# A change to a kernel

A Trainium2 kernel in raw Bass. Each change is traced through the code before it is run; then its result is given, and at the end why.

## The inputs

From the reference program:

~~~python
kernel_name = 'mk_adaln_d1_jaxref_r8_3dc76e'
~~~

The reference program's inputs, by name, type and shape:

~~~text
L0_attn_x: float32 [4, 512, 128]
L0_attn_Wq: float32 [128, 128]
L0_attn_bq: float32 [128]
L0_attn_Wk: float32 [128, 128]
L0_attn_bk: float32 [128]
L0_attn_Wv: float32 [128, 128]
L0_attn_bv: float32 [128]
L0_ffn_ln_w: float32 [128]
L0_ffn_ln_b: float32 [128]
L0_ffn_router_w: float32 [128, 8]
L0_ffn_gate_w: float32 [8, 128, 256]
L0_ffn_up_w: float32 [8, 128, 256]
L0_ffn_down_w: float32 [8, 256, 128]
L0_ffn_sh_gate: float32 [128, 256]
L0_ffn_sh_up: float32 [128, 256]
L0_ffn_sh_down: float32 [256, 128]
L0_c: float32 [4, 128]
L0_wmod: float32 [128, 768]
~~~

## The kernel

This version passes the check below. Parts that the changes do not touch are left out, as marked.

~~~python
from contextlib import ExitStack
import concourse.bass as bass
from concourse import mybir
F32 = mybir.dt.float32
BF16 = mybir.dt.bfloat16
F32R = mybir.dt.float32r
I32 = mybir.dt.int32
ALU = mybir.AluOpType
ACT = mybir.ActivationFunctionType
AX_X = mybir.AxisListType.X
P = 128
B = 4
L = 512
H = 128
T = L // P
NT = B * T
E = 8
I = 256
IC = I // P
NS = NT + E - 1
ZW = 2 * H + 2
REGION = B * L + P
SPARE = E + NS - NT
EPS = 1e-5
LOWEST = -3.3895313892515355e38
RSQRT_MAGIC = float(0x5F3759DF)
ROUND_P = 1.5 * (1 << 23) * P
class Steps:
    def __init__(self, eng, sem):
        self.eng, self.sem, self.count = eng, sem, 0
    def then(self, instruction):
        instruction.then_inc(self.sem, 1)
        self.count += 1
    def done(self):
        self.eng.wait_ge(self.sem, self.count)
    def chain(self, instruction):
        self.then(instruction)
        self.done()
def adaln_block(nc, x, vecs, bv, wmod, wqkv, router_w, w_gu, w_down, sh_gu, sh_down, out):
    regions = nc.dram_tensor("regions", [E * REGION + (SPARE - E) * P, ZW], F32).ap()
    mod_dram = nc.dram_tensor("mod_dram", [B, 5 * H], F32).ap()
    ctx = ExitStack()
    with ctx:
        def sb(name, shape, dt=F32):
            return ctx.enter_context(nc.sbuf_tensor(name, shape, dt))
        def bank(name):
            return ctx.enter_context(nc.psum_tensor(name, [P, 512], F32))
        def sem(name):
            return ctx.enter_context(nc.semaphore(name))
        xs = sb("xs", [P, NT, H])
# ... lines 51 to 56 left out
        w_gu_hi = sb("w_gu_hi", [P, E * 2 * I], F32R)
        w_gu_lo = sb("w_gu_lo", [P, E * 2 * I], F32R)
# ... lines 59 to 76 left out
        cols = sb("cols", [P, 8])
# ... lines 78 to 106 left out
        st2 = sb("st2", [P, NT, 6])
        mv2 = sb("mv2", [P, NT, 2])
# ... lines 109 to 132 left out
        rank_of = sb("rank_of", [P, NT, E])
# ... lines 134 to 144 left out
        slot_exp_i = sb("slot_exp_i", [P, NS], I32)
        slot_row_i = sb("slot_row_i", [P, NS], I32)
        sh_silu = sb("sh_silu", [P, 2, L])
        sh_hid = sb("sh_hid", [P, 4, L])
        xsT = sb("xsT", [P, 2, P])
        xs_hi = sb("xs_hi", [P, 2, P], F32R)
        xs_lo = sb("xs_lo", [P, 2, P], F32R)
        sl_hidT = sb("sl_hidT", [P, 2, IC, P])
        y_sl = w_gu_sb[:, 0:NS * H].rearrange("p (s h) -> p s h", s=NS)
        sl_silu = w_gu_sb[:, NS * H:NS * H + 2 * I].rearrange("p (k i) -> p k i", k=2)
        sl_hid = w_gu_sb[:, NS * H + 2 * I:NS * H + 4 * I].rearrange("p (k i) -> p k i", k=2)
        S = [bank("S0"), bank("S1")]
        PT = [bank("PT0"), bank("PT1")]
        O = [bank("O0"), bank("O1")]
        M = [bank("M0"), bank("M1")]
# ... lines 160 to 162 left out
        ld_gu, ld_down = sem("ld_gu"), sem("ld_down")
# ... lines 164 to 175 left out
        pT_up, pT_done, o_up, x1_done = sem("pT_up"), sem("pT_done"), sem("o_up"), sem("x1_done")
        xres_done, inv_done = sem("xres_done"), sem("inv_done")
        st2_done, mv2_done, h2u_done, h2_done = sem("st2_done"), sem("mv2_done"), sem("h2u_done"), sem("h2_done")
        st3_done, mv3_done, z_done, w_done = sem("st3_done"), sem("mv3_done"), sem("z_done"), sem("w_done")
        gh2_done, xb_done = sem("gh2_done"), sem("xb_done")
        zT_up, xfT_done, xf_split, lg_up, lg_done = sem("zT_up"), sem("xfT_done"), sem("xf_split"), sem("lg_up"), sem("lg_done")
        xf_hi_done, w_hi_done, w_lo_done, sh_hi_done, sh_lo_done = (sem(n) for n in ("xf_hi_done", "w_hi_done", "w_lo_done", "sh_hi_done", "sh_lo_done"))
        top_done, tanh_done, hot_done, seen_done = sem("top_done"), sem("tanh_done"), sem("hot_done"), sem("seen_done")
        total_done, rank_up, rank_read, place_done = sem("total_done"), sem("rank_up"), sem("rank_read"), sem("place_done")
        placed, padded, dummy_stored = sem("placed"), sem("padded"), sem("dummy_stored")
        behind_done, sexp_done, srow_done = sem("behind_done"), sem("sexp_done"), sem("srow_done")
        shg_up, shu_up, shsilu_done, shhid_done = sem("shg_up"), sem("shu_up"), sem("shsilu_done"), sem("shhid_done")
        shd_up, base_done, base_stored = sem("shd_up"), sem("base_done"), sem("base_stored")
        slot_in_sem = [sem(f"slot_in{s}") for s in range(NS)]
        xs_up, xs_done, xhi_done, xlo_done = sem("xs_up"), sem("xs_done"), sem("xhi_done"), sem("xlo_done")
        gu_up, ss_done, sh_done = sem("gu_up"), sem("ss_done"), sem("sh_done")
# ... lines 192 to 196 left out
        WARM = (4, 5, 4, 3, 0)
        CONSTS = 13
        WC = E * 2 * I // B
        SH_BANKS = [M, S, PT, S, PT, S, PT, S]
        def tiles(buf, b):
            return buf[:, T * b:T * b + T]
        def over(ap, shape):
            return ap.broadcast_to(shape)
        block = ctx.enter_context(nc.Block())
        @block.sync
        def _(sp):
            sp.dma_start(vec_rows[:, :], vecs).then_inc(ld_vec, 16)
            sp.dma_start(tiles(xs, 0), x_v[0]).then_inc(ld_x[0], 16)
            sp.dma_start(wmod_sb[:, :], wmod).then_inc(ld_wmod, 16)
            sp.dma_start(wqkv_sb[:, :, :], wqkv).then_inc(ld_wqkv, 16)
            sp.dma_start(bv_rows[:, :], bv.partition_broadcast(B)).then_inc(ld_bv, 16)
            for b in range(1, B):
                sp.dma_start(tiles(xs, b), x_v[b]).then_inc(ld_x[b], 16)
            sp.dma_start(router_sb[:, :], router_w).then_inc(ld_router, 16)
            sp.dma_start(sh_gu_sb[:, :], sh_gu).then_inc(ld_sh_gu, 16)
# ... lines 217 to 230 left out
            def store_base(b):
                sp.wait_ge(base_done, b + 1)
                sp.dma_start(out_v[b], tiles(xs, b)).then_inc(base_stored, 16)
# ... lines 234 to 253 left out
        def _(pool):
            def hot(buf, fill):
                pool.affine_select(out=buf[:, :], in_=buf[:, :], pattern=[[-1, P]], base=0, channel_multiplier=1,
                                   compare_op=ALU.not_equal, fill=fill).then_inc(c_done, 1)
            def ramp(buf, pattern, base=0, channel=0):
                pool.iota(buf, pattern=pattern, base=base, channel_multiplier=channel,
                          allow_small_or_imprecise_dtypes=True).then_inc(c_done, 1)
# ... lines 261 to 284 left out
            def residual(b):
                pool.wait_ge(norm_done, T * (b + 1))
                pool.wait_ge(bc_in[b], 16)
                pool.tensor_tensor(tiles(xs, b), tiles(xs, b), over(bc[:, b, 4:5, :], [P, T, H]),
                                   ALU.add).then_inc(xres_done, 1)
            def gates(b):
                pool.wait_ge(bc_in[b], 16)
                pool.tensor_tensor(sh_down_gb[:, b], sh_down_sb[:, :, :], over(bc[:, b, 1:2, :], [P, IC, H]),
                                   ALU.mult).then_inc(shd_done, 1)
                pool.tensor_copy(tiles(zw, b)[:, :, H + 1:2 * H + 1], over(bc[:, b, 1:2, :], [P, T, H])).then_inc(gate_copied, 1)
            def base_rows(b):
                pool.wait_ge(h2_done, T * (b + 1))
                if b >= 1:
                    pool.wait_ge(xb_done, b)
                pool.tensor_tensor(gh2[:, :, :], h2[:, :, :], over(bc[:, b, 1:2, :], [P, T, H]), ALU.mult).then_inc(gh2_done, 1)
                pool.wait_ge(gh2_done, b + 1)
                pool.tensor_tensor(tiles(xs, b), gh2[:, :, :], tiles(xs, b), ALU.add).then_inc(xb_done, 1)
            def split_rows(b):
                pool.wait_ge(xf_hi_done, b + 1)
                pool.tensor_tensor(xf_lo[:, b, :], xfT[:, :], xf_hi[:, b, :].bitcast(F32), ALU.subtract).then_inc(xf_split, 1)
            def split_weights(b):
                c = slice(WC * b, WC * (b + 1))
                pool.wait_ge(w_hi_done, b + 1)
                pool.tensor_tensor(w_gu_lo[:, c], w_gu_sb[:, c], w_gu_hi[:, c].bitcast(F32), ALU.subtract).then_inc(w_lo_done, 1)
            def place_rows(b):
                pool.wait_ge(place_done, b + 1)
                pool.wait_ge(w_done, b + 1)
                for n in range(T * b, T * b + T):
                    pool.indirect_dma_start(out=regions, out_offset=bass.IndirectOffsetOnAxis(ap=place[:, n:n + 1], axis=0),
                                            in_=zw[:, n, :], in_offset=None).then_inc(placed, 16)
            residual(0)
            pool.wait_ge(ld_sh_down, 16)
            gates(0)
            for b in range(B):
# ... lines 319 to 324 left out
                if b >= 1:
                    base_rows(b - 1)
                    split_rows(b - 1)
                split_weights(b)
                if b >= 2:
                    place_rows(b - 2)
            base_rows(B - 1)
            place_rows(B - 2)
            split_rows(B - 1)
            place_rows(B - 1)
            pool.wait_ge(base_stored, 16 * B)
            pool.wait_ge(dummy_stored, 16)
            for s in range(NS):
                pool.wait_ge(y_done, s + 1)
# ... lines 339 to 341 left out
        def _(act):
            def norm1(b):
                act.wait_ge(r1_done, 1 if b == 0 else 2)
                if b >= 1:
                    act.wait_ge(nT_up, b)
                for t in range(T):
                    n = T * b + t
                    act.activation(normed[:, t, :], xs[:, n, :], ACT.Identity, bias=nmr1[:, n:n + 1],
                                   scale=r1[:, n:n + 1]).then_inc(norm_done, 1)
            def h_rows(b):
                act.wait_ge(nT_up, b + 1)
                act.activation(hT[:, :], M[0][:, :], ACT.Identity, bias=shift_a[:, b:b + 1],
                               scale=scale_a[:, b:b + 1]).then_inc(hT_done, 1)
            def q_rows(b):
                act.wait_ge(q_up, b + 1)
                act.activation(qT[:, :], M[1][:, :], ACT.Identity, bias=bq_h[:, 0:1], scale=1.0 / H).then_inc(qT_done, 1)
            def k_rows(b):
                act.wait_ge(k_up, b + 1)
                act.activation(kT[:, :], M[0][:, :], ACT.Identity, bias=cols[:, 1:2]).then_inc(kT_done, 1)
            def v_rows(b):
                act.wait_ge(v_up, b + 1)
                act.activation(v_sb[:, b % 2], M[1][:, :].rearrange("p (t h) -> p t h", t=T), ACT.Copy).then_inc(v_done, 1)
            def exps(n):
                act.wait_ge(max_done, n + 1)
                if n >= 2:
                    act.wait_ge(pT_up, n - 1)
                act.activation(probs[:, n % 2, :], S[n % 2][:, :], ACT.Exp, bias=neg_max[:, n:n + 1],
                               accum_out=prob_sum[:, n:n + 1]).then_inc(p_done, 1)
            def probs_T(n):
                act.wait_ge(pT_up, n + 1)
                if n >= 2:
                    act.wait_ge(o_up, n - 1)
                act.activation(probsT[:, n % 2, :], PT[n % 2][:, :], ACT.Copy).then_inc(pT_done, 1)
            def xf_rows(b):
                act.wait_ge(zT_up, b + 1)
                if b >= 1:
                    act.wait_ge(lg_up, b)
                    act.wait_ge(xf_split, b)
                act.activation(xfT[:, :], M[0][:, :], ACT.Identity, bias=cols[:, 3:4], scale=cols[:, 2:3]).then_inc(xfT_done, 1)
                act.wait_ge(xfT_done, b + 1)
                act.activation(xf_hi[:, b, :], xfT[:, :], ACT.Copy).then_inc(xf_hi_done, 1)
            def weights_hi(b):
                c = slice(WC * b, WC * (b + 1))
                act.activation(w_gu_hi[:, c], w_gu_sb[:, c], ACT.Copy).then_inc(w_hi_done, 1)
            def shared_silu(k):
                act.wait_ge(shg_up, k + 1)
                if k >= 2:
                    act.wait_ge(shhid_done, k - 1)
                act.activation(sh_silu[:, k % 2, :], SH_BANKS[k][0][:, :], ACT.Silu).then_inc(shsilu_done, 1)
            def score_tanh(b):
                act.wait_ge(top_done, b + 1)
                act.activation(tiles(tanh_top, b), tiles(top, b), ACT.Tanh, scale=0.5).then_inc(tanh_done, 1)
            act.wait_ge(cols_done, 1)
            act.activation(silu_c[:, :], cols[:, 4:8], ACT.Silu).then_inc(silu_done, 1)
            act.wait_ge(cols_done, 2)
            norm1(0)
            act.wait_ge(modc_done, 2)
            h_rows(0)
            q_rows(0)
            k_rows(0)
            exps(0)
            v_rows(0)
            exps(1)
            norm1(1)
            for b in range(B):
                n = T * b
                nxt = b + 1 < B
                probs_T(n)
                if nxt and b >= 1:
                    norm1(b + 1)
                if b >= 2:
                    score_tanh(b - 2)
                exps(n + 2)
                probs_T(n + 1)
                if nxt:
                    h_rows(b + 1)
                exps(n + 3)
                probs_T(n + 2)
                if nxt:
                    q_rows(b + 1)
                    k_rows(b + 1)
# ... lines 423 to 429 left out
                if b == 0:
                    act.wait_ge(ld_sh_gu, 16)
                    act.activation(sh_gu_hi[:, :], sh_gu_sb[:, :], ACT.Copy).then_inc(sh_hi_done, 1)
                    act.wait_ge(ld_gu, 16)
                if b >= 1:
                    xf_rows(b - 1)
                if nxt:
                    exps(n + T)
                weights_hi(b)
                if nxt:
                    exps(n + T + 1)
            shared_silu(2)
            score_tanh(B - 2)
            shared_silu(3)
            xf_rows(B - 1)
            shared_silu(4)
            score_tanh(B - 1)
            for k in range(5, 2 * B):
                shared_silu(k)
            act.wait_ge(w_lo_done, B)
            for s in range(NS + 2):
                if s < NS:
                    act.wait_ge(xs_up, s + 1)
                    if s >= 2:
                        act.wait_ge(xlo_done, s - 1)
                    act.activation(xsT[:, s % 2, :], M[s % 2][:, 0:P], ACT.Identity, bias=cols[:, 3:4],
                                   scale=cols[:, 2:3]).then_inc(xs_done, 1)
                if 1 <= s <= NS:
                    k = s - 1
                    act.wait_ge(gu_up, k + 1)
                    if k >= 2:
                        act.wait_ge(sh_done, k - 1)
# ... lines 462 to 471 left out
        def _(dve):
            small = Steps(dve, dve_step)
            routing = Steps(dve, route_step)
            def rsqrt(v, t, r, mv, lo, hi, done=None, between=()):
                v, t, r = v[:, lo:hi], t[:, lo:hi], r[:, lo:hi]
                q = root_q[:, lo:hi]
                between = list(between)
                def other():
                    if between:
                        between.pop(0)()
                small.then(dve.tensor_scalar(v, mv[:, lo:hi, 1], EPS, None, ALU.add))
                other()
                small.done()
                small.then(dve.tensor_scalar(r.bitcast(I32), v.bitcast(I32), -0.5, RSQRT_MAGIC, ALU.mult, ALU.add))
                other()
                small.done()
                small.then(dve.tensor_tensor(t, r, r, ALU.mult))
                other()
                small.done()
                small.then(dve.scalar_tensor_tensor(out=t, in0=t, scalar=-0.5, in1=v, op0=ALU.mult, op1=ALU.mult))
                other()
                small.done()
                small.then(dve.scalar_tensor_tensor(out=r, in0=t, scalar=1.5, in1=r, op0=ALU.add, op1=ALU.mult))
                other()
                small.done()
                small.then(dve.tensor_tensor(t, r, r, ALU.mult))
                small.then(dve.tensor_scalar(q, r, 0.375, None, ALU.mult))
                other()
                small.done()
                small.then(dve.tensor_tensor(t, t, v, ALU.mult))
                other()
                small.done()
                small.then(dve.scalar_tensor_tensor(out=t, in0=t, scalar=-10.0 / 3.0, in1=t, op0=ALU.add, op1=ALU.mult))
                other()
                small.done()
                small.then(dve.scalar_tensor_tensor(out=r, in0=t, scalar=5.0, in1=q, op0=ALU.add, op1=ALU.mult))
                while between:
                    other()
                small.done()
            def norm1_stats(lo, hi, k, between=()):
                for n in range(lo, hi):
                    dve.bn_stats(st1[:, n, :], xs[:, n, :]).then_inc(st1_done, 1)
                for n in range(lo, hi):
                    dve.wait_ge(st1_done, n + 1)
                    dve.bn_aggr(mv1[:, n, :], st1[:, n, :]).then_inc(mv1_done, 1)
                dve.wait_ge(mv1_done, hi)
                rsqrt(v1, t1, r1, mv1, lo, hi, between=between)
                dve.scalar_tensor_tensor(out=nmr1[:, lo:hi], in0=mv1[:, lo:hi, 0], scalar=-1.0, in1=r1[:, lo:hi],
                                         op0=ALU.mult, op1=ALU.mult).then_inc(r1_done, 1)
            def score_max(n):
                dve.wait_ge(s_up, n + 1)
                dve.tensor_reduce(neg_max[:, n:n + 1], S[n % 2][:, :], AX_X, ALU.max, negate=True).then_inc(max_done, 1)
            def invert_sum(n):
                dve.wait_ge(p_done, n + 1)
                dve.reciprocal(prob_inv[:, n:n + 1], prob_sum[:, n:n + 1]).then_inc(inv_done, 1)
            def attention_out(n):
                dve.wait_ge(inv_done, n + 1)
                dve.wait_ge(xres_done, n // T + 1)
                dve.wait_ge(o_up, n + 1)
                dve.scalar_tensor_tensor(out=xs[:, n, :], in0=O[n % 2][:, 0:H], scalar=prob_inv[:, n:n + 1],
                                         in1=xs[:, n, :], op0=ALU.mult, op1=ALU.add).then_inc(x1_done, 1)
            def norm2_stats(b):
                for n in range(T * b, T * b + T):
                    dve.wait_ge(x1_done, n + 1)
                    dve.bn_stats(st2[:, n, :], xs[:, n, :]).then_inc(st2_done, 1)
                for n in range(T * b, T * b + T):
                    dve.wait_ge(st2_done, n + 1)
                    dve.bn_aggr(mv2[:, n, :], st2[:, n, :]).then_inc(mv2_done, 1)
                dve.wait_ge(mv2_done, T * (b + 1))
            def norm2_centre(n):
                b, t = n // T, n % T
                dve.scalar_tensor_tensor(out=h2u[:, t, :], in0=xs[:, n, :], scalar=mv2[:, n, 0:1], in1=bc[:, b, 3, :],
                                         op0=ALU.subtract, op1=ALU.mult).then_inc(h2u_done, 1)
            def norm2(b, between=()):
                lo, hi = T * b, T * b + T
                norm2_stats(b)
                if b >= 1:
                    dve.wait_ge(h2_done, lo)
                rsqrt(v2, t2, r2, mv2, lo, hi,
                      between=[lambda n=n: norm2_centre(n) for n in range(lo, hi)] + list(between))
                if b >= 1:
                    dve.wait_ge(gh2_done, b)
                for n in range(lo, hi):
                    dve.wait_ge(h2u_done, n + 1)
                    dve.scalar_tensor_tensor(out=h2[:, n - lo, :], in0=h2u[:, n - lo, :], scalar=r2[:, n:n + 1], in1=bc[:, b, 2, :],
                                             op0=ALU.mult, op1=ALU.add).then_inc(h2_done, 1)
            def norm3(b, between=()):
                lo, hi = T * b, T * b + T
                for n in range(lo, hi):
                    dve.wait_ge(h2_done, n + 1)
                    dve.bn_stats(st3[:, n, :], h2[:, n - lo, :]).then_inc(st3_done, 1)
                for n in range(lo, hi):
                    dve.wait_ge(st3_done, n + 1)
                    dve.bn_aggr(mv3[:, n, :], st3[:, n, :]).then_inc(mv3_done, 1)
                dve.wait_ge(mv3_done, hi)
                rsqrt(v3, t3, r3, mv3, lo, hi, between=between)
                for n in range(lo, hi):
                    dve.tensor_scalar(zw[:, n, 0:H], h2[:, n - lo, :], mv3[:, n, 0:1], r3[:, n:n + 1],
                                      ALU.subtract, ALU.mult).then_inc(z_done, 1)
            def shared_hidden(k):
                dve.wait_ge(shsilu_done, k + 1)
                dve.wait_ge(shu_up, k + 1)
                if k >= 4:
                    dve.wait_ge(shd_up, (k - 4) // IC + 1)
                dve.tensor_tensor(sh_hid[:, k % 4, :], sh_silu[:, k % 2, :], SH_BANKS[k][1][:, :], ALU.mult).then_inc(shhid_done, 1)
            def shared_out(b):
                dve.wait_ge(shd_up, b + 1)
                dve.wait_ge(xb_done, b + 1)
                dve.tensor_tensor(tiles(xs, b), O[b % 2][:, :].rearrange("p (t h) -> p t h", t=T), tiles(xs, b),
                                  ALU.add).then_inc(base_done, 1)
            def routes(b):
                lg = M[1][:, 0:T * E].rearrange("p (t e) -> p t e", t=T)
                hot_b, seen_b = onehot[:, b], seen[:, b]
                def largest():
                    dve.wait_ge(lg_up, b + 1)
                    dve.tensor_reduce(tiles(top, b), lg, AX_X, ALU.max).then_inc(top_done, 1)
                def where():
                    dve.wait_ge(top_done, b + 1)
                    dve.tensor_tensor(tiles(is_top, b), lg, over(tiles(top, b).unsqueeze(2), [P, T, E]), ALU.is_equal
                                      ).then_inc(lg_done, 1)
                def candidates():
                    dve.wait_ge(lg_done, b + 1)
                    routing.then(dve.scalar_tensor_tensor(out=tiles(cand, b), in0=tiles(is_top, b), scalar=-float(E),
                                                          in1=over(iota_e[:, :].unsqueeze(1), [P, T, E]), op0=ALU.mult, op1=ALU.add))
                def lowest():
                    routing.done()
                    routing.then(dve.tensor_reduce(tiles(first, b), tiles(cand, b), AX_X, ALU.min))
                def hot():
                    routing.done()
                    dve.tensor_tensor(hot_b, over(iota_e8[:, :].unsqueeze(2), [P, E, T]),
                                      over(tiles(first, b).unsqueeze(1), [P, E, T]), ALU.is_equal).then_inc(hot_done, 1)
                def count_seen():
                    dve.wait_ge(hot_done, b + 1)
                    dve.tensor_tensor_scan(seen_b.rearrange("p e t -> p (e t)"), same_e[:, :, :].rearrange("p e t -> p (e t)"),
                                           hot_b.rearrange("p e t -> p (e t)"), 0.0, ALU.mult, ALU.add).then_inc(seen_done, 1)
                def total():
                    dve.wait_ge(seen_done, b + 1)
                    if b == 0:
                        dve.tensor_copy(seen_all[:, 1, :], seen_b[:, :, T - 1]).then_inc(total_done, 1)
                    else:
                        dve.wait_ge(total_done, b)
                        dve.tensor_tensor(seen_all[:, b + 1, :], seen_all[:, b, :], seen_b[:, :, T - 1], ALU.add).then_inc(total_done, 1)
                def its_region():
                    routing.then(dve.tensor_scalar(tiles(region, b), tiles(first, b), float(E), float(REGION), ALU.add, ALU.mult))
                return [largest, where, candidates, lowest, hot, count_seen, total, its_region]
            def places(b):
                def pick():
                    dve.wait_ge(rank_up, b + 1)
                    dve.tensor_tensor(tiles(rank_of, b), M[1][:, 0:T * E].rearrange("p (e t) -> p t e", e=E),
                                      onehot[:, b].rearrange("p e t -> p t e"), ALU.mult).then_inc(rank_read, 1)
                def add():
                    dve.wait_ge(rank_read, b + 1)
                    routing.then(dve.tensor_reduce(tiles(rank, b), tiles(rank_of, b), AX_X, ALU.add))
                def place_them():
                    routing.done()
                    dve.tensor_tensor(tiles(place, b), tiles(rank, b), tiles(region, b), ALU.add).then_inc(place_done, 1)
                def score():
                    dve.wait_ge(tanh_done, b + 1)
                    dve.tensor_scalar(tiles(zw, b)[:, :, H], tiles(tanh_top, b), 0.5, 0.5, ALU.mult, ALU.add).then_inc(w_done, 1)
                return [pick, add, score, place_them]
            def slot_tables():
                counts = M[1][:, T * E:T * E + E]
                dve.tensor_scalar(count_up[:, :], counts, (P - 1) / 2, ROUND_P, ALU.add, ALU.add).then_inc(rank_read, 1)
                dve.tensor_tensor(behind[:, :], counts, region_at[:, :], ALU.add).then_inc(behind_done, 1)
                dve.wait_ge(rank_read, B + 1)
                small.chain(dve.tensor_scalar(slots_128[:, :], count_up[:, :], -ROUND_P, None, ALU.add))
                small.chain(dve.tensor_tensor_scan(end_128[:, :], ones_e[:, :], slots_128[:, :], 0.0, ALU.mult, ALU.add))
                small.chain(dve.tensor_tensor(slot_past[:, :, :], over(end_128[:, :].unsqueeze(1), [P, NS, E]),
                                              over(iota_s[:, :].unsqueeze(2), [P, NS, E]), ALU.is_le))
                small.then(dve.tensor_reduce(slot_exp[:, :], slot_past[:, :, :], AX_X, ALU.add))
                small.chain(dve.tensor_tensor(past_128[:, :, :], slot_past[:, :, :], over(slots_128[:, :].unsqueeze(1), [P, NS, E]),
                                              ALU.mult))
                small.then(dve.tensor_reduce(start_128[:, :], past_128[:, :, :], AX_X, ALU.add))
                small.chain(dve.scalar_tensor_tensor(out=slot_at[:, :], in0=slot_exp[:, :], scalar=float(REGION), in1=iota_s[:, :],
                                                     op0=ALU.mult, op1=ALU.add))
                dve.tensor_tensor(slot_row_i[:, :], slot_at[:, :], start_128[:, :], ALU.subtract).then_inc(srow_done, 1)
                dve.tensor_scalar(slot_exp_i[:, :], slot_exp[:, :], float(E - 1), None, ALU.min).then_inc(sexp_done, 1)
            def weigh_values(lo, hi):
                for b in range(lo, hi):
                    dve.wait_ge(bc_in[b], 16)
                dve.tensor_tensor(wv_ga[:, lo:hi, :], over(wqkv_sb[:, 2:3, :], [P, hi - lo, H]), bc[:, lo:hi, 0, :],
                                  ALU.mult).then_inc(wv_done, 1)
# ... lines 654 to 706 left out
                    score_max(n + T)
                    score_max(n + T + 1)
                    invert_sum(n + T)
            norm2(B - 1, between=[lambda: shared_hidden(1)] + routes(B - 2))
            norm3(B - 1, between=places(B - 2) + [lambda: shared_hidden(2)])
            shared_hidden(3)
            shared_out(0)
            for step in routes(B - 1):
                step()
            shared_hidden(4)
            for step in places(B - 1):
                step()
            slot_tables()
            shared_hidden(5)
            shared_out(1)
            shared_hidden(6)
            shared_out(2)
            shared_hidden(7)
            shared_out(3)
            for s in range(NS + 3):
                if s < NS:
                    if s >= 2:
                        dve.wait_ge(gu_up, s - 1)
                    dve.wait_ge(xs_done, s + 1)
                    dve.tensor_copy(xs_hi[:, s % 2, :], xsT[:, s % 2, :]).then_inc(xhi_done, 1)
                    dve.wait_ge(xhi_done, s + 1)
                    dve.tensor_tensor(xs_lo[:, s % 2, :], xsT[:, s % 2, :], xs_hi[:, s % 2, :].bitcast(F32),
                                      ALU.subtract).then_inc(xlo_done, 1)
                if 1 <= s <= NS:
                    k = s - 1
# ... lines 737 to 746 left out
        def _(pe):
            def transposes(dst, src_of, count):
                for t in range(count):
                    last = pe.transpose(dst[:, t * P:(t + 1) * P], src_of(t), ident[:, :])
                return last
            def split_product(dst, l_hi, l_lo, r_hi, r_lo):
                pe.matmul(dst, l_hi, r_hi, start=True, stop=False)
                pe.matmul(dst, l_hi, r_lo, start=False, stop=False)
                return pe.matmul(dst, l_lo, r_hi, start=False, stop=True)
            def rows_T(b):
                pe.wait_ge(norm_done, T * (b + 1))
                if b >= 3:
                    pe.wait_ge(xfT_done, b - 2)
                elif b >= 1:
                    pe.wait_ge(kT_done, b)
                else:
                    pe.wait_ge(cols_done, 1)
                transposes(M[0], lambda t: normed[:, t, :], T).then_inc(nT_up, 1)
            def q_product(b):
                pe.wait_ge(hT_done, b + 1)
                if b >= 3:
                    pe.wait_ge(rank_read, b - 2)
                elif b >= 1:
                    pe.wait_ge(v_done, b)
                else:
                    pe.wait_ge(modc_done, 2)
                pe.matmul(M[1][:, :], wqkv_sb[:, 0, :], hT[:, :], start=True, stop=True).then_inc(q_up, 1)
            def k_product(b):
                pe.matmul(M[0][:, :], wqkv_sb[:, 1, :], hT[:, :], start=True, stop=True).then_inc(k_up, 1)
            def v_product(b):
                pe.wait_ge(qT_done, b + 1)
                pe.wait_ge(wv_done, 1 if b == 0 else 2)
                for t in range(T):
                    last = pe.matmul(M[1][:, t * H:(t + 1) * H], hT[:, t * P:(t + 1) * P], wv_ga[:, b, :], start=True, stop=True)
                last.then_inc(v_up, 1)
            def scores(n):
                b, t = n // T, n % T
                if t == 0:
                    pe.wait_ge(kT_done, b + 1)
                if n >= 2:
                    pe.wait_ge(p_done, n - 1)
                pe.matmul(S[n % 2][:, :], qT[:, t * P:(t + 1) * P], kT[:, :], start=True, stop=False)
                pe.matmul(S[n % 2][:, t * P:(t + 1) * P], ident_b[:, :], mask_diag[:, :], start=False, stop=True).then_inc(s_up, 1)
            def probs_up(n):
                pe.wait_ge(p_done, n + 1)
                if n >= 2:
                    pe.wait_ge(pT_done, n - 1)
                transposes(PT[n % 2], lambda k: probs[:, n % 2, k * P:(k + 1) * P], T).then_inc(pT_up, 1)
            def attend(n):
                pe.wait_ge(pT_done, n + 1)
                if n % T == 0:
                    pe.wait_ge(v_done, n // T + 1)
                if n >= 2:
                    pe.wait_ge(x1_done, n - 1)
                for k in range(T):
                    last = pe.matmul(O[n % 2][:, 0:H], probsT[:, n % 2, k * P:(k + 1) * P], v_sb[:, n // T % 2, k, :], start=(k == 0), stop=(k == T - 1))
                last.then_inc(o_up, 1)
            def z_T(b):
                pe.wait_ge(z_done, T * (b + 1))
                if b + 2 < B:
                    pe.wait_ge(kT_done, b + 3)
                else:
                    pe.wait_ge(xfT_done, b)
                    pe.wait_ge(shsilu_done, 1)
                transposes(M[0], lambda t: zw[:, T * b + t, 0:H], T).then_inc(zT_up, 1)
            def logits(b):
                pe.wait_ge(xfT_done, b + 1)
                if b + 2 < B:
                    pe.wait_ge(v_done, b + 3)
                else:
                    pe.wait_ge(rank_read, b)
                    pe.wait_ge(shhid_done, 1)
                for t in range(T):
                    last = pe.matmul(M[1][:, t * E:(t + 1) * E], xfT[:, t * P:(t + 1) * P], router_sb[:, :], start=True, stop=True)
                last.then_inc(lg_up, 1)
            def rank_product(b):
                pe.wait_ge(lg_done, b + 1)
                if b == B - 2:
                    pe.wait_ge(shhid_done, 1)
                pe.wait_ge(hot_done, b + 1)
                r = M[1][:, 0:T * E]
                pe.matmul(r, not_before[:, :], onehot[:, b].rearrange("p e t -> p (e t)"), start=True, stop=False)
                pe.wait_ge(seen_done, b + 1)
                if b >= 1:
                    pe.wait_ge(total_done, b)
                    pe.matmul(r, ones_b[:, :], over(seen_all[:, b, :].unsqueeze(2), [P, E, T]), start=False, stop=False)
                last = pe.matmul(r, ones_b[:, :], seen[:, b].rearrange("p e t -> p (e t)"), start=False, stop=True)
                if b == B - 1:
                    pe.wait_ge(total_done, B)
                    last = pe.matmul(M[1][:, T * E:T * E + E], ones_b[:, :], seen_all[:, B, :], start=True, stop=True)
                last.then_inc(rank_up, 1)
            def shared_in(k):
                b, c = k // IC, k % IC
                gate, up = SH_BANKS[k]
                if k == 0:
                    pe.wait_ge(sh_lo_done, 1)
                    pe.wait_ge(rank_read, B - 2)
                    pe.wait_ge(xfT_done, B - 2)
                elif k <= 2:
                    pe.wait_ge(p_done, NT)
                    pe.wait_ge(pT_done, NT)
                else:
                    pe.wait_ge(shhid_done, k - 1)
                if c == 0:
                    pe.wait_ge(xf_split, b + 1)
                cg, cu = slice(c * P, (c + 1) * P), slice(I + c * P, I + (c + 1) * P)
                split_product(gate[:, :], sh_gu_hi[:, cg], sh_gu_lo[:, cg], xf_hi[:, b, :], xf_lo[:, b, :]).then_inc(shg_up, 1)
                split_product(up[:, :], sh_gu_hi[:, cu], sh_gu_lo[:, cu], xf_hi[:, b, :], xf_lo[:, b, :]).then_inc(shu_up, 1)
            def shared_out(b):
                pe.wait_ge(shhid_done, IC * (b + 1))
                pe.wait_ge(shd_done, b + 1)
                if b >= 2:
                    pe.wait_ge(base_done, b - 1)
                else:
                    pe.wait_ge(x1_done, NT)
                for t in range(T):
                    for c in range(IC):
                        last = pe.matmul(O[b % 2][:, t * H:(t + 1) * H], sh_hid[:, (IC * b + c) % 4, t * P:(t + 1) * P], sh_down_gb[:, b, c, :],
                                         start=(c == 0), stop=(c == IC - 1))
                last.then_inc(shd_up, 1)
            def keep_warm(count):
                for _ in range(count):
                    pe.matmul(O[0][:, :], warm[:, 0:P], warm[:, :], start=True, stop=True)
# ... lines 870 to 892 left out
            for b in range(B):
# ... lines 894 to 900 left out
                    rows_T(b + 1)
                scores(n + 3)
                attend(n + 1)
                if b >= 2:
                    rank_product(b - 2)
                probs_up(n + 2)
                if nxt:
                    q_product(b + 1)
                else:
                    shared_in(0)
                attend(n + 2)
                if nxt:
                    k_product(b + 1)
                probs_up(n + 3)
# ... lines 915 to 930 left out
            shared_out(0)
            rank_product(B - 2)
            shared_in(3)
            z_T(B - 1)
            shared_in(4)
            logits(B - 1)
            shared_out(1)
            rank_product(B - 1)
            shared_in(5)
            shared_in(6)
            shared_out(2)
            shared_in(7)
# ... lines 943 to 949 left out
            def slot_T(s):
                pe.wait_ge(slot_in_sem[s], 16)
                if s >= 2:
                    pe.wait_ge(xs_done, s - 1)
                else:
                    pe.wait_ge(xfT_done, B)
                pe.transpose(M[s % 2][:, 0:P], zw[:, s, 0:H], ident[:, :]).then_inc(xs_up, 1)
            def slot_in(s):
                pe.wait_ge(xlo_done, s + 1)
                if s >= 2:
                    pe.wait_ge(sh_done, s - 1)
                else:
                    pe.wait_ge(shhid_done, IC * B)
                cols_e = bass.ds(expert[s] * (2 * I), 2 * I)
                split_product(S[s % 2][:, :], xs_hi[:, s % 2, :], xs_lo[:, s % 2, :], w_gu_hi[:, cols_e], w_gu_lo[:, cols_e]
                              ).then_inc(gu_up, 1)
            def slot_hid_T(s):
                pe.wait_ge(sh_done, s + 1)
                if s >= 2:
                    pe.wait_ge(ht_done, s - 1)
                transposes(PT[s % 2], lambda c: sl_hid[:, s % 2, c * P:(c + 1) * P], IC).then_inc(ht_up, 1)
            def slot_out(s):
                pe.wait_ge(ht_done, s + 1)
                if s >= 2:
                    pe.wait_ge(y_done, s - 1)
                else:
                    pe.wait_ge(base_done, B)
                for c in range(IC):
                    last = pe.matmul(O[s % 2][:, 0:H], sl_hidT[:, s % 2, c, :],
                                     w_down_sb[:, bass.ds(expert[s] * (IC * H) + c * H, H)], start=(c == 0), stop=(c == IC - 1))
                last.then_inc(y_up, 1)
# ... lines 981 to 990 left out
def kernel(**inputs):
# ... lines 992 to 1010 left out
    args = [nc.dram_tensor(k, v.shape, mybir.dt.from_np(v.dtype), kind="ExternalInput").ap() for k, v in arrays.items()]
    out = nc.dram_tensor("out_0", (B * L + SPARE * P, H), F32, kind="ExternalOutput").ap()
# ... lines 1013 to 1016 left out
~~~

## The check

Each version is built for the chip and then run in the instruction-level simulator with its race detector on. The run must end, and the outputs must be finite and agree with the reference within bounds. A version can fail by a data race, a semaphore race, a deadlock, NaN or inf, wrong values, a read of memory that it has not written, or a refusal by the build. The simulator fills memory that was never written with NaN and refuses most reads of bytes that still belong to an earlier tile.

## Change 1, to the kernel above

~~~diff
--- before.py
+++ after.py
@@ -145,10 +145,11 @@
         slot_exp_i = sb("slot_exp_i", [P, NS], I32)
         slot_row_i = sb("slot_row_i", [P, NS], I32)
         sh_silu = sb("sh_silu", [P, 2, L])
+        sh_up = sb("sh_up", [P, 2, L])
         sh_hid = sb("sh_hid", [P, 4, L])
-        xsT = sb("xsT", [P, 2, P])
-        xs_hi = sb("xs_hi", [P, 2, P], F32R)
-        xs_lo = sb("xs_lo", [P, 2, P], F32R)
+        xsT = sb("xsT", [P, 3, P])
+        xs_hi = sb("xs_hi", [P, 3, P], F32R)
+        xs_lo = sb("xs_lo", [P, 3, P], F32R)
         sl_hidT = sb("sl_hidT", [P, 2, IC, P])
         y_sl = w_gu_sb[:, 0:NS * H].rearrange("p (s h) -> p s h", s=NS)
         sl_silu = w_gu_sb[:, NS * H:NS * H + 2 * I].rearrange("p (k i) -> p k i", k=2)
@@ -185,6 +186,7 @@
         placed, padded, dummy_stored = sem("placed"), sem("padded"), sem("dummy_stored")
         behind_done, sexp_done, srow_done = sem("behind_done"), sem("sexp_done"), sem("srow_done")
         shg_up, shu_up, shsilu_done, shhid_done = sem("shg_up"), sem("shu_up"), sem("shsilu_done"), sem("shhid_done")
+        shup_done = sem("shup_done")
         shd_up, base_done, base_stored = sem("shd_up"), sem("base_done"), sem("base_stored")
         slot_in_sem = [sem(f"slot_in{s}") for s in range(NS)]
         xs_up, xs_done, xhi_done, xlo_done = sem("xs_up"), sem("xs_done"), sem("xhi_done"), sem("xlo_done")
@@ -200,6 +202,8 @@
         SH_BANKS = [M, S, PT, S, PT, S, PT, S]
         def tiles(buf, b):
             return buf[:, T * b:T * b + T]
+        def rank_psum(b):
+            return O[0][:, H:H + T * E] if b < B - 2 else M[1][:, 0:T * E]
         def over(ap, shape):
             return ap.broadcast_to(shape)
         block = ctx.enter_context(nc.Block())
@@ -312,6 +316,13 @@
                 for n in range(T * b, T * b + T):
                     pool.indirect_dma_start(out=regions, out_offset=bass.IndirectOffsetOnAxis(ap=place[:, n:n + 1], axis=0),
                                             in_=zw[:, n, :], in_offset=None).then_inc(placed, 16)
+            def shared_hidden(k):
+                pool.wait_ge(shsilu_done, k + 1)
+                pool.wait_ge(shup_done, k)
+                pool.wait_ge(shhid_done, k)
+                if k >= 4:
+                    pool.wait_ge(shd_up, (k - 4) // IC + 1)
+                pool.tensor_tensor(sh_hid[:, k % 4, :], sh_silu[:, k % 2, :], sh_up[:, k % 2, :], ALU.mult).then_inc(shhid_done, 1)
             residual(0)
             pool.wait_ge(ld_sh_down, 16)
             gates(0)
@@ -325,13 +336,20 @@
                 if b >= 1:
                     base_rows(b - 1)
                     split_rows(b - 1)
-                split_weights(b)
                 if b >= 2:
                     place_rows(b - 2)
+                if b >= 1:
+                    split_weights(b - 1)
+            shared_hidden(1)
+            shared_hidden(2)
             base_rows(B - 1)
+            shared_hidden(3)
+            shared_hidden(4)
             place_rows(B - 2)
             split_rows(B - 1)
+            shared_hidden(5)
             place_rows(B - 1)
+            split_weights(B - 1)
             pool.wait_ge(base_stored, 16 * B)
             pool.wait_ge(dummy_stored, 16)
             for s in range(NS):
@@ -382,12 +400,19 @@
                 act.activation(xf_hi[:, b, :], xfT[:, :], ACT.Copy).then_inc(xf_hi_done, 1)
             def weights_hi(b):
                 c = slice(WC * b, WC * (b + 1))
+                if b == 0:
+                    act.wait_ge(ld_gu, 16)
                 act.activation(w_gu_hi[:, c], w_gu_sb[:, c], ACT.Copy).then_inc(w_hi_done, 1)
             def shared_silu(k):
                 act.wait_ge(shg_up, k + 1)
                 if k >= 2:
                     act.wait_ge(shhid_done, k - 1)
                 act.activation(sh_silu[:, k % 2, :], SH_BANKS[k][0][:, :], ACT.Silu).then_inc(shsilu_done, 1)
+            def shared_up(k):
+                act.wait_ge(shu_up, k + 1)
+                if k >= 3:
+                    act.wait_ge(shhid_done, k - 1)
+                act.activation(sh_up[:, k % 2, :], SH_BANKS[k][1][:, :], ACT.Copy).then_inc(shup_done, 1)
             def score_tanh(b):
                 act.wait_ge(top_done, b + 1)
                 act.activation(tiles(tanh_top, b), tiles(top, b), ACT.Tanh, scale=0.5).then_inc(tanh_done, 1)
@@ -400,22 +425,23 @@
             q_rows(0)
             k_rows(0)
             exps(0)
+            exps(1)
             v_rows(0)
-            exps(1)
-            norm1(1)
             for b in range(B):
                 n = T * b
                 nxt = b + 1 < B
                 probs_T(n)
-                if nxt and b >= 1:
+                if nxt:
                     norm1(b + 1)
+                exps(n + 2)
+                probs_T(n + 1)
+                if nxt:
+                    h_rows(b + 1)
+                exps(n + 3)
                 if b >= 2:
                     score_tanh(b - 2)
-                exps(n + 2)
-                probs_T(n + 1)
-                if nxt:
-                    h_rows(b + 1)
-                exps(n + 3)
+                if b >= 1:
+                    weights_hi(b - 1)
                 probs_T(n + 2)
                 if nxt:
                     q_rows(b + 1)
@@ -430,29 +456,34 @@
                 if b == 0:
                     act.wait_ge(ld_sh_gu, 16)
                     act.activation(sh_gu_hi[:, :], sh_gu_sb[:, :], ACT.Copy).then_inc(sh_hi_done, 1)
-                    act.wait_ge(ld_gu, 16)
                 if b >= 1:
                     xf_rows(b - 1)
                 if nxt:
                     exps(n + T)
-                weights_hi(b)
                 if nxt:
                     exps(n + T + 1)
+            shared_up(1)
             shared_silu(2)
+            shared_up(2)
             score_tanh(B - 2)
             shared_silu(3)
+            shared_up(3)
+            weights_hi(B - 1)
+            shared_silu(4)
+            shared_up(4)
             xf_rows(B - 1)
-            shared_silu(4)
+            shared_silu(5)
+            shared_up(5)
             score_tanh(B - 1)
-            for k in range(5, 2 * B):
+            for k in range(6, 2 * B):
                 shared_silu(k)
             act.wait_ge(w_lo_done, B)
             for s in range(NS + 2):
                 if s < NS:
                     act.wait_ge(xs_up, s + 1)
-                    if s >= 2:
-                        act.wait_ge(xlo_done, s - 1)
-                    act.activation(xsT[:, s % 2, :], M[s % 2][:, 0:P], ACT.Identity, bias=cols[:, 3:4],
+                    if s >= 3:
+                        act.wait_ge(xlo_done, s - 2)
+                    act.activation(xsT[:, s % 3, :], M[s % 2][:, 0:P], ACT.Identity, bias=cols[:, 3:4],
                                    scale=cols[:, 2:3]).then_inc(xs_done, 1)
                 if 1 <= s <= NS:
                     k = s - 1
@@ -530,21 +561,26 @@
                 dve.wait_ge(o_up, n + 1)
                 dve.scalar_tensor_tensor(out=xs[:, n, :], in0=O[n % 2][:, 0:H], scalar=prob_inv[:, n:n + 1],
                                          in1=xs[:, n, :], op0=ALU.mult, op1=ALU.add).then_inc(x1_done, 1)
-            def norm2_stats(b):
-                for n in range(T * b, T * b + T):
-                    dve.wait_ge(x1_done, n + 1)
-                    dve.bn_stats(st2[:, n, :], xs[:, n, :]).then_inc(st2_done, 1)
-                for n in range(T * b, T * b + T):
-                    dve.wait_ge(st2_done, n + 1)
-                    dve.bn_aggr(mv2[:, n, :], st2[:, n, :]).then_inc(mv2_done, 1)
-                dve.wait_ge(mv2_done, T * (b + 1))
+                if n % T >= 1:
+                    norm2_stats(n - 1)
+                if n % T >= 2:
+                    norm2_aggr(n - 2)
+            def norm2_stats(n):
+                dve.wait_ge(x1_done, n + 1)
+                dve.bn_stats(st2[:, n, :], xs[:, n, :]).then_inc(st2_done, 1)
+            def norm2_aggr(n):
+                dve.wait_ge(st2_done, n + 1)
+                dve.bn_aggr(mv2[:, n, :], st2[:, n, :]).then_inc(mv2_done, 1)
             def norm2_centre(n):
                 b, t = n // T, n % T
                 dve.scalar_tensor_tensor(out=h2u[:, t, :], in0=xs[:, n, :], scalar=mv2[:, n, 0:1], in1=bc[:, b, 3, :],
                                          op0=ALU.subtract, op1=ALU.mult).then_inc(h2u_done, 1)
             def norm2(b, between=()):
                 lo, hi = T * b, T * b + T
-                norm2_stats(b)
+                norm2_stats(hi - 1)
+                norm2_aggr(hi - 2)
+                norm2_aggr(hi - 1)
+                dve.wait_ge(mv2_done, hi)
                 if b >= 1:
                     dve.wait_ge(h2_done, lo)
                 rsqrt(v2, t2, r2, mv2, lo, hi,
@@ -571,6 +607,8 @@
             def shared_hidden(k):
                 dve.wait_ge(shsilu_done, k + 1)
                 dve.wait_ge(shu_up, k + 1)
+                if k >= 1:
+                    dve.wait_ge(shhid_done, k)
                 if k >= 4:
                     dve.wait_ge(shd_up, (k - 4) // IC + 1)
                 dve.tensor_tensor(sh_hid[:, k % 4, :], sh_silu[:, k % 2, :], SH_BANKS[k][1][:, :], ALU.mult).then_inc(shhid_done, 1)
@@ -617,7 +655,9 @@
             def places(b):
                 def pick():
                     dve.wait_ge(rank_up, b + 1)
-                    dve.tensor_tensor(tiles(rank_of, b), M[1][:, 0:T * E].rearrange("p (e t) -> p t e", e=E),
+                    if b < B - 2:
+                        dve.wait_ge(o_up, T * (b + 2) + 3)
+                    dve.tensor_tensor(tiles(rank_of, b), rank_psum(b).rearrange("p (e t) -> p t e", e=E),
                                       onehot[:, b].rearrange("p e t -> p t e"), ALU.mult).then_inc(rank_read, 1)
                 def add():
                     dve.wait_ge(rank_read, b + 1)
@@ -707,30 +747,27 @@
                     score_max(n + T)
                     score_max(n + T + 1)
                     invert_sum(n + T)
-            norm2(B - 1, between=[lambda: shared_hidden(1)] + routes(B - 2))
-            norm3(B - 1, between=places(B - 2) + [lambda: shared_hidden(2)])
-            shared_hidden(3)
+            norm2(B - 1, between=routes(B - 2))
+            norm3(B - 1, between=places(B - 2))
             shared_out(0)
             for step in routes(B - 1):
                 step()
-            shared_hidden(4)
             for step in places(B - 1):
                 step()
             slot_tables()
-            shared_hidden(5)
             shared_out(1)
             shared_hidden(6)
+            shared_hidden(7)
             shared_out(2)
-            shared_hidden(7)
             shared_out(3)
             for s in range(NS + 3):
                 if s < NS:
-                    if s >= 2:
-                        dve.wait_ge(gu_up, s - 1)
+                    if s >= 3:
+                        dve.wait_ge(gu_up, s - 2)
                     dve.wait_ge(xs_done, s + 1)
-                    dve.tensor_copy(xs_hi[:, s % 2, :], xsT[:, s % 2, :]).then_inc(xhi_done, 1)
+                    dve.tensor_copy(xs_hi[:, s % 3, :], xsT[:, s % 3, :]).then_inc(xhi_done, 1)
                     dve.wait_ge(xhi_done, s + 1)
-                    dve.tensor_tensor(xs_lo[:, s % 2, :], xsT[:, s % 2, :], xs_hi[:, s % 2, :].bitcast(F32),
+                    dve.tensor_tensor(xs_lo[:, s % 3, :], xsT[:, s % 3, :], xs_hi[:, s % 3, :].bitcast(F32),
                                       ALU.subtract).then_inc(xlo_done, 1)
                 if 1 <= s <= NS:
                     k = s - 1
@@ -765,7 +802,7 @@
             def q_product(b):
                 pe.wait_ge(hT_done, b + 1)
                 if b >= 3:
-                    pe.wait_ge(rank_read, b - 2)
+                    pe.wait_ge(lg_done, b - 2)
                 elif b >= 1:
                     pe.wait_ge(v_done, b)
                 else:
@@ -798,6 +835,8 @@
                     pe.wait_ge(v_done, n // T + 1)
                 if n >= 2:
                     pe.wait_ge(x1_done, n - 1)
+                if n % T == 0 and n // T == B - 1:
+                    pe.wait_ge(rank_read, B - 3)
                 for k in range(T):
                     last = pe.matmul(O[n % 2][:, 0:H], probsT[:, n % 2, k * P:(k + 1) * P], v_sb[:, n // T % 2, k, :], start=(k == 0), stop=(k == T - 1))
                 last.then_inc(o_up, 1)
@@ -813,18 +852,20 @@
                 pe.wait_ge(xfT_done, b + 1)
                 if b + 2 < B:
                     pe.wait_ge(v_done, b + 3)
+                elif b == B - 2:
+                    pe.wait_ge(shhid_done, 1)
                 else:
                     pe.wait_ge(rank_read, b)
-                    pe.wait_ge(shhid_done, 1)
                 for t in range(T):
                     last = pe.matmul(M[1][:, t * E:(t + 1) * E], xfT[:, t * P:(t + 1) * P], router_sb[:, :], start=True, stop=True)
                 last.then_inc(lg_up, 1)
             def rank_product(b):
-                pe.wait_ge(lg_done, b + 1)
-                if b == B - 2:
-                    pe.wait_ge(shhid_done, 1)
+                if b < B - 2:
+                    pe.wait_ge(x1_done, T * (b + 3) - 2)
+                else:
+                    pe.wait_ge(lg_done, b + 1)
+                r = rank_psum(b)
                 pe.wait_ge(hot_done, b + 1)
-                r = M[1][:, 0:T * E]
                 pe.matmul(r, not_before[:, :], onehot[:, b].rearrange("p e t -> p (e t)"), start=True, stop=False)
                 pe.wait_ge(seen_done, b + 1)
                 if b >= 1:
@@ -840,7 +881,7 @@
                 gate, up = SH_BANKS[k]
                 if k == 0:
                     pe.wait_ge(sh_lo_done, 1)
-                    pe.wait_ge(rank_read, B - 2)
+                    pe.wait_ge(lg_done, B - 2)
                     pe.wait_ge(xfT_done, B - 2)
                 elif k <= 2:
                     pe.wait_ge(p_done, NT)
@@ -859,6 +900,7 @@
                     pe.wait_ge(base_done, b - 1)
                 else:
                     pe.wait_ge(x1_done, NT)
+                    pe.wait_ge(rank_read, B - 2)
                 for t in range(T):
                     for c in range(IC):
                         last = pe.matmul(O[b % 2][:, t * H:(t + 1) * H], sh_hid[:, (IC * b + c) % 4, t * P:(t + 1) * P], sh_down_gb[:, b, c, :],
@@ -901,13 +943,13 @@
                     rows_T(b + 1)
                 scores(n + 3)
                 attend(n + 1)
+                probs_up(n + 2)
+                if nxt:
+                    q_product(b + 1)
+                else:
+                    shared_in(0)
                 if b >= 2:
                     rank_product(b - 2)
-                probs_up(n + 2)
-                if nxt:
-                    q_product(b + 1)
-                else:
-                    shared_in(0)
                 attend(n + 2)
                 if nxt:
                     k_product(b + 1)
@@ -931,12 +973,12 @@
             shared_out(0)
             rank_product(B - 2)
             shared_in(3)
+            shared_in(4)
             z_T(B - 1)
-            shared_in(4)
+            shared_in(5)
             logits(B - 1)
             shared_out(1)
             rank_product(B - 1)
-            shared_in(5)
             shared_in(6)
             shared_out(2)
             shared_in(7)
@@ -961,7 +1003,7 @@
                 else:
                     pe.wait_ge(shhid_done, IC * B)
                 cols_e = bass.ds(expert[s] * (2 * I), 2 * I)
-                split_product(S[s % 2][:, :], xs_hi[:, s % 2, :], xs_lo[:, s % 2, :], w_gu_hi[:, cols_e], w_gu_lo[:, cols_e]
+                split_product(S[s % 2][:, :], xs_hi[:, s % 3, :], xs_lo[:, s % 3, :], w_gu_hi[:, cols_e], w_gu_lo[:, cols_e]
                               ).then_inc(gu_up, 1)
             def slot_hid_T(s):
                 pe.wait_ge(sh_done, s + 1)
~~~

### Trace

1. Hunks in order.
- New SBUF `sh_up` [P,2,L]; `xsT`, `xs_hi`, `xs_lo` go from 2 to 3 slots.
- New semaphore `shup_done`.
- `rank_psum(b)`: `O[0][:, 128:160]` for b=0,1; `M[1][:, 0:32]` for b=2,3.
- Pool `shared_hidden(k)`: reads `sh_silu`, `sh_up`, writes `sh_hid`, increments `shhid_done`.
- Pool order: `split_weights` one trip later; `shared_hidden(1..5)` in the tail.
- ACT: `ld_gu` wait moves into `weights_hi(0)`; new `shared_up(k)` copies `SH_BANKS[k][1]` to `sh_up`.
- ACT order: `norm1`, `score_tanh`, `weights_hi` moved; tail reordered; `xsT` index s%3.
- DVE: `norm2_stats`/`norm2_aggr` per tile; `shared_hidden` waits `shhid_done>=k`; `pick` reads `rank_psum`, waits `o_up`; DVE keeps hidden 6, 7; slot index s%3.
- PE: waits changed in `q_product`, `attend`, `logits`, `rank_product`, `shared_in`, `shared_out`; `rank_product` and the tail reordered.

2. Operands. Pool `shared_hidden` reads and writes SBUF only. ACT `shared_up` reads a PSUM bank and writes SBUF, which is legal. `sh_up` slot k%2 is written by `shared_up(k)`, the k-th increment of `shup_done` for k=1..5; the pool waits `shup_done>=k`. Slot reuse at k=3 waits `shhid_done>=2`, which covers hidden(1), the reader of slot 1. Growth: 4096 + 3×512 = 5632 bytes per partition; the total cannot be formed.

3. `shhid_done` now has two producers. The DVE call for k=0 is partly left out: kernel. Pool k=1..5 waits `shhid_done>=k`, DVE k=6,7 waits `>=k`, so each increment follows the one before and every value has one meaning.

4. PE tail in order: `shared_out(0)`, `rank_product(2)`, `shared_in(3)`, `shared_in(4)`, `z_T(3)`, `shared_in(5)`, `logits(3)`, `shared_out(1)`, `rank_product(3)`. Does it form a cycle with the pool tail: hidden(1), hidden(2), `base_rows(3)`, hidden(3), hidden(4), `place_rows(2)`, `split_rows(3)`, hidden(5)?
- `shared_out(0)` needs `shhid_done>=2` (pool hidden(1)) and `rank_read>=2` (pick(1), in the loop).
- `rank_product(2)` needs `lg_done>=3`, `hot_done>=3`, from `routes(2)` inside `norm2(3)`.
- `shared_in(3)` needs `shhid_done>=2`. `shared_in(4)` needs `shhid_done>=3` and, with c=0 and b=2, `xf_split>=3` from `split_rows(2)` in the pool loop trip b=3.
- `z_T(3)` needs `z_done>=16` from `norm3(3)`, whose `places(2)` needs `rank_up>=3` (issued earlier on PE) and `tanh_done>=3`. ACT `score_tanh(2)` follows `shared_up(2)`, which needs only `shared_in(2)`.
- Pool hidden(3) follows `base_rows(3)`, which waits `h2_done>=16` from `norm2(3)`, independent of the tail.
- Hidden(4) needs silu(4), up(4) and `shd_up>=1`. Silu(4) waits `shhid_done>=3`, met by hidden(2).
- ACT `xf_rows(3)` waits `zT_up>=4`, `lg_up>=3`, `xf_split>=3`, all earlier. `shared_in(5)` waits `shhid_done>=4`.
- `logits(3)` needs `xfT_done>=4` and `rank_read>=3`. `shared_in(6)` needs `xf_split>=4`; `split_rows(3)` follows `place_rows(2)`, which needs only `places(2)`.
- Hidden(5) needs `shd_up>=1`; `place_rows(3)` needs `places(3)`, which needs `rank_product(3)` after `shared_out(1)` (`shhid_done>=4`). DVE hidden(6) needs `shd_up>=2`.
Each wait points backward; the tail holds no cycle.

5. Shared banks. `shared_in(k)` for k>=3 waits `shhid_done>=k-1`, that is hidden(k-2). Pool hidden(k-2) waited on silu(k-2) and up(k-2), the two ACT readers of that bank pair, so the overwrite is ordered through the pool.

6. Rank product in O[0]. `rank_product(0)` runs in PE trip b=2 (n=8), after `attend(9)` and before `attend(10)`. It waits `x1_done >= T*(0+3)-2 = 10`. The last DVE read of O[0] is `attention_out(8)` (count 9), so 10 covers it. Can 10 be reached? `attention_out(9)` needs `o_up>=10` from `attend(9)`, issued earlier. Its place on DVE relative to `routes(0)` is left out. For b=1: `x1_done>=14`, trip n=12, same shape.

7. `attend(10)` then writes columns 0:128 with `start=True`. The Trainium skill (PSUM — Partial Sum Buffer) states that such a matmul clears the written bits of the bank and not the data. The rank group is closed and matmuls complete in program order (TensorE: Matmul & The Clock Gate), so columns 128:160 survive. Pick(0) waits `o_up>=11`, that is `attend(10)`; pick(1) waits 15, `attend(14)`.

8. Next PE write to O[0] after pick(0) is `attend(12)`: `n % T == 0 and n // T == B - 1` waits `rank_read>=1`. After pick(1) the next O[0] write is `shared_out(0)`, which waits `rank_read>=2`. `rank_product(1)` overwrites 128:160 after `attend(12)`, so pick(0) has ended. `keep_warm` writes all of O[0]; its calls are left out, with `WARM` ending in 0. Pick(0) and `attention_out(10)` are both on DVE and read disjoint columns.

9. Does moving `rank_product` later close a cycle in the loop? PE now issues `q_product(3)` before `rank_product(0)`. It waits `lg_done>=1`, from `where` of `routes(0)`, and `hT_done>=4`. Pick(0) needs `attend(10)`, which needs `x1_done>=9`, `pT_done>=11` and, through `rank_product(0)`, `x1_done>=10`. `probs_T(10)` on ACT now follows `score_tanh(0)` (`top_done>=1`) and `weights_hi(1)`. Formerly `score_tanh(0)` stood earlier still, so that wait is looser. `places(0)` must follow `attention_out(9)` on DVE. The old `q_product(3)` waited on pick(0), which stood before `q_rows(3)`. In the tail pattern `routes(b-1)` rides in `norm2(b)` and `places(b-1)` in `norm3(b)`; for b=0 the loop's placement is in lines 654 to 706 and is left out.

10. M[1] hand-over. `q_product(3)` overwrites logits(0); readers `largest` and `where` are covered by `lg_done>=1`, since `where` waits `top_done`. `shared_in(0)` waits `lg_done>=2` likewise. `logits(2)` waits `shhid_done>=1`, the reader of M[1] as up bank for k=0. `rank_product(2)` waits `lg_done>=3`, and PE order carries the `shhid_done` wait.

11. Weights. `weights_hi(0..2)` run in trips 1..3, `weights_hi(3)` in the tail; the pool splits match with `w_hi_done>=b+1`. `split_weights(3)` follows `place_rows(3)`; ACT waits `w_lo_done>=4` before the slot loop, which guards the aliases of `w_gu_sb`. PE `slot_in` inherits this through `xs_done` and `xlo_done`.

12. norm2 split. For tile t=1: stats(0); t=2: stats(1), aggr(0); t=3: stats(2), aggr(1); `norm2`: stats(3), aggr(2), aggr(3). Counts rise in n order, each with its wait, and `mv2_done>=hi` precedes the reads.

13. Slots mod 3. ACT at s=3 waits `xlo_done>=1` (slot 0 read); DVE at s=3 waits `gu_up>=1`. M[s%2] keeps `xs_done>=s-1`. At s=22 slot 1 waits `xlo_done>=20`, the reader of s=19.

14. `norm1(1)` moves after `probs_T(0)`; it waits `nT_up>=1` and `r1_done>=2`, and `rows_T(1)` precedes `scores(3)`, with `pT_up>=1` coming from `probs_up(0)`, whose place is left out.

15. Weighing. No printed line shows a fault. The riskiest new access is pick(0) reading `O[0][:, 128:160]` among the attention writes, closed by `dve.wait_ge(o_up, T * (b + 2) + 3)` and `pe.wait_ge(rank_read, B - 3)`. Residual risks are a cycle through the unprinted DVE loop (step 9) and SBUF space. The forecast is a pass.

Verdict before the run: it passes the check (chance of passing: 66 in 100).

### Result

The version passed the check.

## Why change 1 passed

A near version failed with a data race:

~~~text
PsumBankConflict: PSUM bank conflict (core 0): PE WRITE(O0) and the earlier DVE READ(O0) both use PSUM bank 4, partitions 0-31, and nothing orders them: the earlier instruction is DVE instruction #196 and engine PE is only synchronized with DVE instructions through #181.
Prior Instruction I-1393 : DVE TensorTensor wait:S[rank_up]>=1 out=[dt.float32@rank_of_set:[[128, 128], [1, 32]]] in=[dt.float32@O0_set+128:[[512, 128], [1, 4], [4, 8]], dt.bfloat16@onehot_set:[[128, 128], [1, 4], [4, 8]]] op=AluOpType.mult  update:S[rank_read]++1
[cut]
~~~

From that version to this one:

~~~diff
--- before.py
+++ after.py
@@ -656,4 +656,6 @@
                 def pick():
                     dve.wait_ge(rank_up, b + 1)
+                    if b < B - 2:
+                        dve.wait_ge(o_up, T * (b + 2) + 3)
                     dve.tensor_tensor(tiles(rank_of, b), rank_psum(b).rearrange("p (e t) -> p t e", e=E),
                                       onehot[:, b].rearrange("p e t -> p t e"), ALU.mult).then_inc(rank_read, 1)
~~~

The rule comes from the Trainium skill (PSUM — Partial Sum Buffer): two engines on one bank × quadrant at once collide, even on disjoint columns, so PSUM is guarded by bank. The change puts the rank result of b=0,1 into `O[0][:, H:H + T * E]`, columns 128:160, while `attend` keeps writing `O[n % 2][:, 0:H]` in the same bank.

PE issues `rank_product(0)` and then `attend(10)`. With only `dve.wait_ge(rank_up, b + 1)`, `pick` may read `O0` while `attend(10)` writes it, since the last wait of `attend(10)` on DVE is `x1_done>=9`. The near version's message shows this: I-1393 waits `rank_up>=1`, reads `O0_set+128` and writes `rank_of`, which is pick(0), and a PE write of `O0` is unordered with it. The message as cut does not print that write; it is likely `attend(10)`.

The added `dve.wait_ge(o_up, T * (b + 2) + 3)` gives 11 for b=0 and 15 for b=1, the completions of `attend(10)` and `attend(14)`. The later writers wait for the read: `attend(12)` on `rank_read>=1`, `shared_out(0)` on `rank_read>=2`. The base kernel had no such exposure: the rank of b=0,1 sat in `M[1]`, whose next writers, `q_product(3)` and `shared_in(0)`, waited on `rank_read`. Neither version was run on a chip.

The trace in hindsight. Steps 7, 8 and 15 decided it: they named the read of `O[0][:, 128:160]` by pick(0) as the riskiest access and both closing waits, with the counts 11, 15, 1 and 2. Step 7 quoted the `o_up` wait without stating the bank collision rule that requires it. Steps 3, 6, 8, 9 and 14 rested on left-out lines: the k=0 call, the DVE loop order, the `keep_warm` calls and the place of `probs_up(0)`. The pass settles, for the simulator, the doubts about a cycle through the DVE loop and about `keep_warm`; the build settles SBUF space.

To carry over. When a result moves into spare columns of a PSUM bank that PE keeps writing, check for each PE write to that bank issued after the producer that the reader waits for that write or the write waits for the read; disjoint columns do not separate them.
